# A change to a kernel

A Trainium2 kernel in Tile. Each change is traced through the code before it is run; then its result is given, and at the end why.

## The inputs

From the reference program:

~~~python
kernel_name = 'mk_conv_seq_d2_conv_nhwc96_6575f0'
~~~

The reference program's inputs, by name, type and shape:

~~~text
x: float32 [4, 128, 96, 96]
L0_conv_g_w: float32 [64, 128]
L0_conv_g_b: float32 [64]
L0_conv_theta_w: float32 [64, 128]
L0_conv_theta_b: float32 [64]
L0_conv_phi_w: float32 [64, 128]
L0_conv_phi_b: float32 [64]
L0_conv_W_w: float32 [128, 64]
L0_conv_W_b: float32 [128]
L0_conv_bn_gamma: float32 [128]
L0_conv_bn_beta: float32 [128]
L0_conv_bn_mean: float32 [128]
L0_conv_bn_var: float32 [128]
L1_conv_g_w: float32 [64, 128]
L1_conv_g_b: float32 [64]
L1_conv_theta_w: float32 [64, 128]
L1_conv_theta_b: float32 [64]
L1_conv_phi_w: float32 [64, 128]
L1_conv_phi_b: float32 [64]
L1_conv_W_w: float32 [128, 64]
L1_conv_W_b: float32 [128]
L1_conv_bn_gamma: float32 [128]
L1_conv_bn_beta: float32 [128]
L1_conv_bn_mean: float32 [128]
L1_conv_bn_var: float32 [128]
~~~

## The kernel

This version passes the check below. Parts that the changes do not touch are left out, as marked.

~~~python
from contextlib import ExitStack
import concourse.bass as bass
import concourse.tile as tile
from concourse import mybir
from concourse.bass import ts
from concourse.masks import make_identity
from concourse._compat import with_exitstack
F32 = mybir.dt.float32
I32 = mybir.dt.int32
AF = mybir.ActivationFunctionType
ALU = mybir.AluOpType
AX = mybir.AxisListType
PSUM = bass.MemoryType.PSUM
P = 128
B, C, CI, H, W = 4, 128, 64, 96, 96
HW = H * W
NK = (H // 2) * (W // 2)
QT = 512
NQ = HW // QT
KT = 128
NKT = NK // KT
GT = 6
CC = 4 * W
MC = 384
NMC = NK // MC
BN_EPS = 1e-5
PARAMS = ["g_w", "g_b", "theta_w", "theta_b", "phi_w", "phi_b", "W_w", "W_b",
          "bn_gamma", "bn_beta", "bn_mean", "bn_var"]
PT = 2 * QT
NP = HW // PT
KB = 2
NB = NKT // KB
FIRST = 7
NU = 4
UB = 3
UN = 4 * W
UK = UN // 4
TB = NKT // 2
STEPS = (8, 9, 11, 12, 14, 17, 20, 23)
THETAS = 6
ALONE = (1, 10)
LOADS = (4, 12)
STORE = 3
DRAIN = 15
MIX = 22
FOLDS = (8, 9, 11, 12, 15), (17, 18, 20, 21, 24)
HALVES = (11, 1)
SOON = 8
NORM, PROJECT = (1, 11), (3, 13)
PREPARE = (1, 4, 10)
SQ = 32
EXPS = 5
WARM = (5, 3)
CYCLE = 2 * NB
ORDER = ((0, 0), (1, 0), (0, 1), (2, 0), (1, 1), (3, 0), (2, 1), (3, 1))
# ... lines 56 to 62 stand in the diff
    nc = tc.nc
    const = ctx.enter_context(tc.tile_pool(name="const", bufs=1))
    prep = ctx.enter_context(tc.tile_pool(name="prep", bufs=1))
    xp = ctx.enter_context(tc.tile_pool(name="xp", bufs=3))
    kvp = ctx.enter_context(tc.tile_pool(name="kvp", bufs=2))
    work = ctx.enter_context(tc.tile_pool(name="work", bufs=2))
    rowp = ctx.enter_context(
        tc.tile_pool(name="rowp", bufs=2, space=bass.MemoryType.DRAM)
    )
    ps_sc = ctx.enter_context(tc.tile_pool(name="ps_sc", bufs=2, space=PSUM))
    ps_av = ctx.enter_context(tc.tile_pool(name="ps_av", bufs=1, space=PSUM))
    ps_misc = ctx.enter_context(tc.tile_pool(name="ps_misc", bufs=2, space=PSUM))
    engines = {mybir.EngineType.PE, mybir.EngineType.DVE, mybir.EngineType.Activation,
               mybir.EngineType.SP, mybir.EngineType.Pool}
    ctx.enter_context(tc.manual_schedule(engines=engines))
    ident = const.tile([P, P], F32, name="ident")
    make_identity(nc, ident)
    eps = const.tile([P, 1], F32, name="eps")
    nc.vector.memset(eps, BN_EPS)
    nshift = const.tile([P, 1], F32, name="nshift")
    nc.vector.memset(nshift, -SHIFT)
    ones = const.tile([P, CI], F32, name="ones")
    nc.vector.memset(ones, 1.0)
    extra = len(ORDER) * NP + 1
    notes = const.tile([P, extra + 2, 2], F32, name="notes")
    nc.vector.memset(notes, 0.0)
    square_rows = const.tile([SQ, P], F32, name="square_rows")
    stage = const.tile([P, NK], F32, name="stage")
    pooled = const.tile([P, UB * UK], F32, name="pooled")
    pooled_g = const.tile([P, 2, UB * UK], F32, name="pooled_g")
    sums = [const.tile([P, 2, UN], F32, name=f"sums_{i}") for i in range(2)]
    parts = const.tile([P, SQ], F32, name="parts")
    nc.vector.memset(parts, 1.0)
    limits = const.tile([P, 2], F32, name="limits")
    for i, limit in enumerate((SUM_MAX, 1.0 / SUM_MIN)):
        nc.vector.memset(limits[:, i : i + 1], limit)
    def new_x(b):
        return xp.tile([C, HW], F32, tag="x", name=f"x_{b}")
    third, used = new_x(2), [5 * HW // 6]
    def slice_of(n):
        used[0] += n
        return third[:, used[0] - n : used[0]]
    def load_part(b, xt, i, n):
        src = x[b].rearrange("c h w -> c (h w)")
        nc.sync.dma_start(out=xt[:, ts(i, HW // n)], in_=src[:, ts(i, HW // n)])
# ... lines 108 to 112 left out
    def as_row(src):
        return src.rearrange("(o c) -> o c", o=1)
    def transposed(src, rows, cols, name, ps=None):
        if ps is None:
            ps = ps_misc.tile([P, QT], F32, tag="misc", name=f"{name}_ps")
        nc.tensor.transpose(ps[:cols, :rows], src, ident[:rows, :rows])
        t = const.tile([cols, rows], F32, name=name)
        nc.vector.tensor_copy(t, ps[:cols, :rows])
        return t
    def turned(dst, src):
        squares = [(i, j) for i in range(src.shape[0] // SQ) for j in range(src.shape[1] // SQ)]
        def step(some):
            for i, j in some:
                nc.vector.transpose(dst[ts(j, SQ), ts(i, SQ)], src[ts(i, SQ), ts(j, SQ)])
        return [lambda n=n: step(squares[n : n + 4]) for n in range(0, len(squares), 4)]
    class Layer:
        def __init__(self, l, p):
            self.l, self.p, self.col = l, p, {}
        def load_gphi(self, engines):
            self.gphi_nat = prep.tile([2 * CI, C], F32, tag="gphi_nat", name=f"gphi_nat_{self.l}")
            for i, key in enumerate(("g", "phi")):
# ... lines 134 to 137 left out
        def load_W(self, engine):
            self.W_nat = slice_of(CI)
            engine.dma_start(out=self.W_nat, in_=self.p["W_w"])
            self.g_b = slice_of(CI)
# ... lines 142 to 147 left out
        def make_scale(self):
            self.W_bn = slice_of(CI)
# ... lines 150 to 152 left out
            nc.vector.tensor_scalar(self.W_bn, self.W_nat, self.inv, None, ALU.mult)
# ... lines 154 to 156 left out
        def steps_mixed(self):
# ... lines 158 to 162 left out
            def crossed():
                nc.scalar.copy(m[low, 3, :], theta[high])
                nc.scalar.copy(m[high, 1:3, :], w[low].rearrange("p (i c) -> p i c", i=2))
                nc.scalar.copy(m[high, 5, :], theta[low])
# ... lines 167 to 172 left out
                sub(m[high, 0, :], w[high, g], m[high, 1, :])
            def upper():
                for i in (1, 2):
                    sub(m[high, i, :], m[high, i, :], w[high, phi])
                sub(m[high, 3, :], w[high, g], w[high, phi])
                sub(m[high, 4, :], w[high, g], theta[high])
                sub(m[high, 5, :], m[high, 5, :], theta[high])
            def crossed_again():
                nc.scalar.copy(m[high, 6, :], m[low, 6, :])
                nc.scalar.copy(m[low, 0, :], m[high, 0, :])
            def last():
                add(m[high, 6, :], m[high, 6, :], w[high, phi])
            return [crossed, lower, upper, crossed_again, last]
        def steps_theta(self):
            self.theta = const.tile([C, CI], F32, name=f"thetaT_{self.l}")
            return turned(self.theta, self.theta_nat)
        def steps_W(self):
            W = self.W = const.tile([2 * CI, C], F32, name=f"WT_{self.l}")
            both = lambda: nc.scalar.copy(W[CI:, :], W[:CI, :])
            return [self.make_scale] + turned_later(W[:CI, :], self) + [both, self.make_shift]
        def make_shift(self):
            nc.vector.tensor_mul(self.g_b, self.g_b, self.W_bn)
            through = prep.tile([C, 1], F32, name=f"through_{self.l}")
            nc.vector.tensor_reduce(through, self.g_b, AX.X, ALU.add)
            shift = const.tile([C, 1], F32, name=f"shift_{self.l}")
            nc.vector.tensor_sub(shift, self.col["W_b"], self.col["bn_mean"])
            nc.vector.scalar_tensor_tensor(
                shift, shift, self.inv, self.col["bn_beta"], op0=ALU.mult, op1=ALU.add
            )
            nc.vector.tensor_add(shift, shift, through)
            self.shift = shift
        def split_shift(self):
            self.upper, self.lower = (
                const.tile([C, 1], F32, name=f"shift_{self.l}_{i}") for i in range(2)
            )
            for i, both in enumerate((self.upper, self.lower)):
                for h in range(2):
                    nc.scalar.copy(both[ts(h, CI), :], self.shift[ts(i, CI), :])
    def turned_later(dst, layer):
        made = []
        def step(n):
            if not made:
                made.extend(turned(dst, layer.W_bn))
            made[n]()
# ... lines 217 to 225 stand in the diff
        def own(self, l):
            return ts(l, CI), ts(1 - l, CI)
        def left(self, l):
            return ws[l].W[ts(l, CI), :CI]
        def right(self, l):
            return ws[l].W[ts(l, CI), CI:]
        def squares(self, l):
# ... lines 233 to 243 stand in the diff
                    ps[ts(h, CI), :], lhsT=ones[:CI, :], rhs=self.total[:CI, :],
                    start=True, stop=True,
                )
            nc.vector.reciprocal(self.alpha, ps)
# ... lines 248 to 320 stand in the diff
                self.square, rest, big, rest, op0=ALU.mult, op1=ALU.mult
            )
            nc.vector.tensor_reduce(self.total[:, :1], self.square, AX.X, ALU.add)
            nc.vector.tensor_scalar(
                notes[:, extra, :1], self.total[:, :1], self.own_alpha,
                SUM_MAX / RESIDUAL / big, ALU.mult, ALU.mult,
            )
        def note_growth(self):
            for l, w in enumerate(ws):
                nc.vector.tensor_tensor(self.square, w.B, w.B, op=ALU.mult)
                nc.vector.tensor_reduce(self.total[:, :1], self.square, AX.X, ALU.add)
                nc.vector.tensor_scalar(
# ... lines 333 to 351 stand in the diff
            rows = prep.tile([SQ, C], F32, name=f"rows_{name}")
        nc.vector.memset(rows, 0.0)
        for i, (w, key) in enumerate(wanted):
            n = w.p[key].shape[0]
            engine.dma_start(
                out=rows[i : i + 1, :].rearrange("o (h n) -> o h n", n=n),
                in_=as_row(w.p[key]).unsqueeze(1).to_broadcast([1, C // n, n]),
            )
        def make():
            cols = const.tile([C, SQ], F32, name=f"cols_{name}")
            for step in turned(cols, rows):
                step()
            for i, (w, key) in enumerate(wanted):
                w.col[key] = cols[:, i : i + 1]
        return make
    def two_banks(name):
        return [ps_misc.tile([P, QT], F32, tag="misc", name=f"{name}_{i}") for i in range(2)]
    def crosswise(part, take):
        def half(step):
            for c in range(2):
                for i in range(2):
                    out, lhsT, rhs = part(i, ts(i ^ step, CI), c)
                    nc.tensor.matmul(out, lhsT=lhsT, rhs=rhs, start=step == 0, stop=step == 1)
        return (lambda: half(0)), (lambda: half(1)), take
    class Block:
        def __init__(self, xt, w, store, name):
            self.xt, self.w, self.store, self.name = xt, w, store, name
            self.whole, self.gphi = False, stage
        def begin_keys(self):
            name = self.name
            self.phi = kvp.tile([P, NK], F32, tag="phi", name=f"phi_{name}")
            self.gT = kvp.tile([P, NKT, CI], F32, tag="gT", name=f"gT_{name}")
            self.centre = kvp.tile([P, 1], F32, tag="centre", name=f"centre_{name}")
            if not self.whole:
                self.thetas = rowp.tile([P, HW // 2], F32, tag="thetas", name=f"thetas_{name}")
        def keys_of(self, k, c, h):
            if self.whole:
                return self.phi[ts(h, CI), ts(2 * k + c, CI)]
            plane = h if k < TB else 1 - h
            return self.planes()[ts(h, CI), plane, ts(2 * (k % TB) + c, CI)]
        def planes(self):
            return self.phi.rearrange("p (i n) -> p i n", i=2)
        def chunk(self, k, rows):
            first, height, left, width = ((0, 8, 0, 64), (8, 8, 0, 64), (0, 16, 64, 32))[k % 3]
            first += k // 3 * 16
            pixels = self.xt[rows, :].rearrange("p (h w) -> p h w", w=W)
            return pixels[:, first : first + height, left : left + width]
# ... lines 399 to 406 left out
        def products(self, k, ps, upper=True, lower=True):
# ... lines 408 to 410 left out
            cols = slice(0 if upper else QT // 2, QT if lower else QT // 2)
            for c in range(2):
                nc.tensor.matmul(
                    ps[ts(c, CI), cols], lhsT=self.w.gphi[:, ts(c, CI)],
                    rhs=pixels[:, some, :], start=True, stop=True,
                )
        def banks(self, j):
            name = f"gphi_ps_{self.name}_{j}"
# ... lines 419 to 425 left out
        def pooled(self, j):
            pss = self.banks(j)
            for step in (self.products, self.pool):
                for i in range(2):
                    step(j * KB + i, pss[i])
# ... lines 431 to 440 left out
        def chunks(self, j):
            pss = two_banks(f"gphi_ps_{self.name}_{j}")
# ... lines 443 to 447 left out
            def take():
                for i in range(2):
                    self.pool(j * KB + i, pss[i])
            return crosswise(part, take)
        def centring(self, n):
            centre, gphi = self.centre, self.gphi
            nc.vector.tensor_reduce(centre[CI:, :], gphi[CI:, : n * KT], AX.X, ALU.add)
            nc.vector.tensor_scalar(
                centre[CI:, :], centre[CI:, :], -1.0 / (n * KT), None, ALU.mult
            )
        def centred(self, keys):
            nc.scalar.activation(
                self.phi[CI:, keys], self.gphi[CI:, keys], AF.Identity, bias=self.centre[CI:, :]
            )
        def copied(self, keys):
            nc.scalar.copy(self.phi[:CI, keys], self.phi[CI:, keys])
# ... lines 464 to 466 left out
        def square(self, i, k):
# ... lines 468 to 473 left out
    class Unit:
        def __init__(self, blk, u):
            self.blk, self.u, self.name = blk, u, f"{blk.name}_{u}"
            self.s = stage.rearrange("p (i n) -> p i n", n=UN)
            self.half = sums[1][:CI, :, : UN // 2]
            self.steps = (
# ... lines 480 to 489 left out
        def build(self):
            low, high = slice(0, CI), slice(CI, P)
            one, two = sums
            def load(dst, src):
                return lambda: nc.sync.dma_start(out=dst(), in_=src())
            def add(dst, src):
                return lambda: nc.gpsimd.dma_start(out=dst(), in_=src(), accum_op=ALU.add)
# ... lines 497 to 500 left out
            return [
                (2, load(of(two, high), x(0, low))),
                (3, load(lambda: self.half, lambda: self.pixels(0, high)[:, :, UN // 2 :])),
# ... lines 504 to 517 left out
        def both(self, *some):
            self.pss = two_banks(f"unit_ps_{self.name}")
            self.A, self.B = (ps[:, :UN] for ps in self.pss)
            for c in range(2):
                for bank, (lhsT, rhs) in zip(self.pss, some):
                    nc.tensor.matmul(
                        bank[ts(c, CI), :UN], lhsT=lhsT, rhs=rhs[:, c, :], start=True, stop=True
# ... lines 525 to 537 left out
        def split_rest(self):
            self.part(self.mixed(slice(0, CI), 0), self.half, 1)
        def split_sum(self):
            for i in range(2):
                cols = ts(i, UN // 2)
                nc.scalar.copy(self.s[:, 5, cols], self.pss[i][:, cols])
        def second(self):
# ... lines 545 to 548 left out
            nc.scalar.copy(self.s[:, 4, :], self.A)
        def second_sum(self):
            nc.vector.tensor_add(self.s[:, 3, :], self.s[:, 4, :], self.B)
        def third(self):
# ... lines 553 to 556 left out
            nc.scalar.copy(self.s[:, 1, :], self.A)
        def third_sum(self):
            nc.vector.tensor_add(self.s[:, 5, :], self.s[:, 5, :], self.A)
            nc.vector.tensor_sub(self.s[:, 2, :], self.s[:, 1, :], self.B)
            nc.vector.tensor_add(self.s[:, 3, :], self.s[:, 3, :], self.s[:, 2, :])
        def fourth(self):
# ... lines 563 to 567 left out
            nc.scalar.copy(self.s[:, 0, :], self.A)
        def fourth_sum(self):
            nc.vector.tensor_add(self.s[:, 1, :], self.s[:, 1, :], self.A)
            nc.vector.tensor_add(self.s[:, 5, :], self.s[:, 0, :], self.B)
# ... lines 572 to 576 left out
        def fifth_sum(self):
            nc.vector.tensor_sub(self.s[:, 1, :], self.s[:, 1, :], self.A)
            nc.vector.tensor_sub(self.s[:, 2, :], self.B, self.s[:, 2, :])
            nc.vector.tensor_sub(self.s[:, 0, :], self.s[:, 0, :], self.B)
# ... lines 581 to 586 left out
        def sixth_sum(self):
            bias = self.blk.w.col["theta_b"]
            nc.vector.tensor_add(self.s[:, 2, :], self.s[:, 2, :], self.B)
            nc.vector.scalar_tensor_tensor(
                self.s[:, 3, :], self.A, bias, self.s[:, 1, :], op0=ALU.add, op1=ALU.subtract
            )
            nc.vector.tensor_sub(self.s[:, 4, :], self.s[:, 4, :], self.A)
# ... lines 594 to 601 left out
        def seventh_sum(self):
            bias = self.blk.w.col["theta_b"]
            for i, ps in ((1, self.B), (4, self.A)):
# ... lines 605 to 611 left out
        def eighth_sum(self):
            nc.vector.tensor_sub(self.s[:, 4, :], self.s[:, 4, :], self.A)
            nc.vector.tensor_sub(self.s[:, 0, :], self.s[:, 0, :], self.A)
            nc.vector.tensor_add(self.s[:, 0, :], self.s[:, 0, :], self.B)
# ... lines 616 to 618 left out
        def pool(self, side, j, i):
            to = pooled if side else pooled_g[:, self.u % 2, :]
            nc.vector.tensor_reduce(
                to[:, ts(j, UK)].rearrange("p (h w) -> p h w", w=W // 2),
# ... lines 623 to 626 left out
        def pools(self):
# ... lines 628 to 631 left out
            ] + (
                [(23, lambda: self.square(0)), (24, lambda: self.square(1))] if self.u % 2 else []
            ) + ([(23, self.centring), (26, self.spread)] if self.u == 0 else [(24, self.spread)])
        def centring(self):
            centre = self.blk.centre
            nc.vector.tensor_reduce(centre[:CI, :], pooled[:CI, :], AX.X, ALU.add)
            nc.vector.tensor_scalar(
                centre[:CI, :], centre[:CI, :], -1.0 / (UB * UK), None, ALU.mult
            )
        def spread(self):
            src = pooled.rearrange("p (b k) -> p b k", k=32)
            planes = self.blk.planes().rearrange("p i (t k) -> p i t k", k=KT)
            if self.u == 0:
                nc.scalar.copy(self.blk.centre[CI:, :], self.blk.centre[:CI, :])
            dst = planes[:, :, :, ts(self.u, 32)]
            nc.scalar.activation(dst[:, 0], src, AF.Identity, bias=self.blk.centre)
            for h in range(2):
                nc.scalar.copy(dst[ts(1 - h, CI), 1], dst[ts(h, CI), 0])
# ... lines 650 to 658 left out
        def take_mix(self):
            self.mixed_g = stage[:, 2 * UN : 2 * UN + 2 * UB * UK]
            for side in range(2):
                nc.scalar.copy(
                    self.mixed_g[:, ts(side, UB * UK)], self.pss[side][:, : UB * UK]
                )
        def square(self, c):
            src = self.mixed_g[ts(c, CI), :].rearrange("p (b k) -> p b k", k=32)
            for i in range(CI // 32):
                nc.vector.transpose(
                    self.blk.gT[ts(self.u - 1 + c, 32), :, ts(i, 32)], src[ts(i, 32)]
                )
    class Pair:
        def __init__(self, blk, p, number):
            self.blk, self.p, self.number = blk, p, number
            self.name = f"{blk.name}_{p}"
            self.es = {}
            self.last = number == len(ORDER) * NP - 1
            self.folded = not blk.whole and number < late
        def weights(self, h, c):
            rows = ts(h, CI)
            if self.blk.whole:
                return self.blk.w.W[rows, ts(c, CI)]
            return self.blk.w.B[rows, :] if c else ident[rows, rows]
        def runs(self, full):
            if self.blk.whole:
# ... lines 685 to 695 left out
        def theta_alone(self):
# ... lines 697 to 705 left out
            def take():
                self.take_theta(pss[0])
                nc.vector.tensor_add(self.th, self.th, pss[1])
            return make, take
        def take_theta(self, ps):
            if self.number == 2:
                self.th = slice_of(QT)
            else:
                self.th = work.tile([P, QT], F32, tag="theta", name=f"theta_{self.name}", bufs=2)
            nc.scalar.activation(self.th, ps, AF.Identity, bias=self.blk.w.col["theta_b"])
        def scores(self, k, rowwise=False):
            ps = ps_sc.tile([P, PT], F32, tag="sc", name=f"sc_{self.name}_{k}")
# ... lines 718 to 723 left out
            e = work.tile([P, PT], F32, tag="exp", name=f"exp_{self.name}_{k}", bufs=EXPS)
# ... lines 725 to 733 left out
        def values(self, k):
# ... lines 735 to 744 left out
            if k == NKT - 1 and not self.last:
                self.halves = work.tile([P, PT], F32, tag="halves", name=f"halves_{self.name}")
                nc.scalar.copy(self.halves, self.av)
        def last_denominators(self):
            n = QT // 2
            self.rc = self.sum[:, :QT]
            own, other = self.rc[:, :n], self.rc[:, n:]
            den = ps_sc.tile([P, PT], F32, tag="sc", name="den_last_ps")[:, :n]
            for part in (self.sum, self.es[NKT - 1]):
                for i in range(2):
                    for h in range(2):
                        nc.tensor.matmul(
                            den[ts(2 * h + i, SQ), :], lhsT=ones[:, :SQ],
# ... lines 758 to 760 left out
            for k in range(n // P):
                nc.vector.reciprocal(own[:, ts(k, P)], den[:, ts(k, P)])
            nc.vector.tensor_reduce(notes[:, self.number, :1], den, AX.X, ALU.add)
            for k in range(n // P):
                cols = ts(k, P)
                nc.scalar.activation(
                    other[:, cols], own[:, cols], AF.Identity,
                    accum_out=notes[:, self.number + k, 1:],
                )
                for h in range(2):
                    even, odd = (slice(q * SQ, (q + 1) * SQ) for q in (2 * h, 2 * h + 1))
                    nc.scalar.copy(other[even, cols], own[odd, cols])
                    nc.gpsimd.tensor_copy(own[odd, cols], own[even, cols])
        def folds(self):
# ... lines 775 to 800 left out
            def turn():
                turned, m = self.turned[:, :n], n // SQ
                nc.vector.transpose(turned, folded())
                nc.vector.tensor_reduce(
                    parts[:, :m], turned.rearrange("p (b k) -> p b k", k=SQ), AX.X, ALU.add
                )
                both = work.tile([P, 2, SQ], F32, tag="both", name=f"both_{self.name}", bufs=1)
                nc.vector.transpose(both[:, 0, :], parts)
                nc.vector.reciprocal(both[:, 1, :], both[:, 0, :])
                nc.vector.tensor_reduce(notes[:, self.number, :], both, AX.X, ALU.add)
                self.rc = self.halves[:, QT:]
                row = rowp.tile([2, QT], F32, tag="row", name=f"row_{self.name}")
# ... lines 813 to 825 left out
        def turn(self, h):
# ... lines 827 to 831 left out
            nc.vector.tensor_reduce(
                parts[:, ts(h, QT // SQ)],
                self.turned.rearrange("p (b k) -> p b k", k=SQ), AX.X, ALU.add,
            )
        def invert(self):
            four = square_rows.rearrange("p (k q) -> p k q", q=SQ)
            both = work.tile([P, 2, SQ], F32, tag="both", name=f"both_{self.name}", bufs=1)[:SQ]
            for k in range(P // SQ):
                nc.vector.transpose(four[:, k, :], parts[ts(k, SQ), :])
            nc.vector.tensor_reduce(
                both[:, 0, :], four.rearrange("p k q -> p q k"), AX.X, ALU.add
            )
            nc.vector.reciprocal(both[:, 1, :], both[:, 0, :])
            nc.vector.tensor_reduce(notes[:SQ, self.number, :], both, AX.X, ALU.add)
# ... lines 846 to 863 left out
        def multiply(self):
            self.pss = two_banks(f"W_ps_{self.name}")
            n = QT // 2
            if self.folded:
                for c in range(2):
                    for h in range(2):
                        nc.tensor.matmul(
                            self.pss[h][ts(c, CI), :n], lhsT=self.blk.w.B[ts(h, CI), :],
# ... lines 872 to 880 left out
        def add_top(self):
            here, top = self.runs(self.blk.xt), self.halves[:, QT:]
            nc.scalar.activation(top, self.y, AF.Identity, bias=self.blk.w.upper)
# ... lines 884 to 887 left out
        def add(self):
            here = self.runs(self.blk.xt)
            w, n = self.blk.w, QT // 2
            if self.folded:
                for h in range(2):
                    nc.scalar.activation(
                        self.y[:, ts(h, n)], self.pss[h][:, :n], AF.Identity, bias=w.lower
# ... lines 895 to 901 left out
            elif self.number < late:
                for h in range(2):
                    nc.scalar.activation(
                        self.halves[:, ts(h, QT)], self.pss[h], AF.Identity,
# ... lines 906 to 921 left out
        def finish(self, check, result):
# ... lines 923 to 935 left out
            nc.tensor.matmul(
                pss[1][1][:, :n], lhsT=ident, rhs=part(self.blk.xt, 1)[:, 1, :],
# ... lines 938 to 950 left out
            for i in range(2):
                here = part(self.blk.xt, i)
                for h in range(2):
                    dst, ps = here[:, h, :], pss[i][h][:, :n]
                    if i and h:
                        nc.scalar.activation(dst, ps, AF.Identity, bias=self.blk.w.shift)
# ... lines 957 to 961 left out
    def thetas(both):
        pss = two_banks(f"theta_ps_{both[0].name}")
# ... lines 964 to 969 left out
        def take():
            for i in range(2):
                both[i].take_theta(pss[i])
        return crosswise(part, take)
    ws = [Layer(l, p) for l, p in enumerate(layers)]
    ws[0].load_gphi((nc.scalar, nc.sync))
    xs = {0: load_x(0, 12)}
    ws[0].load_theta(nc.scalar)
    first_cols = columns(
        [(ws[0], "theta_b"), (ws[0], "bn_var"), (ws[1], "bn_var")], "first", nc.scalar,
# ... lines 980 to 982 left out
    rest = ("bn_gamma", "bn_beta", "bn_mean", "W_b")
    other_cols = columns(
        [(w, key) for w in ws for key in rest] + [(ws[1], "theta_b")], "other", nc.sync
    )
    for w in ws:
        w.load_W(nc.sync)
    blocks = []
    for b, l in ORDER:
        store = out[b].rearrange("c h w -> c (h w)") if l else None
        blocks.append(Block(None, ws[l], store, f"{b}_{l}"))
    def set_x(n):
        blocks[n].xt = xs[ORDER[n][0]]
    def begin(n):
        blocks[n].begin_keys()
    late = len(blocks) * NP - 2
    blocks[0].whole = True
    pairs = [Pair(blk, p, n * NP + p) for n, blk in enumerate(blocks) for p in range(NP)]
    total = len(pairs) * NB
    warm = ps_av.tile([P, PT], F32, tag="av", name="warm_ps")
    def busy(n):
        for i in range(n):
            nc.tensor.matmul(warm[:, :P], lhsT=ident, rhs=ident, start=True, stop=True)
    set_x(0)
    begin(0)
    b0 = blocks[0]
    busy(WARM[0])
    ws[0].make_gphi()
    for step in ws[0].steps_theta():
        step()
# ... lines 1012 to 1015 left out
    for j in range(1, FIRST):
# ... lines 1017 to 1029 left out
        for i, k in {2: [(0, 0)], 3: [(0, 1)], 4: [(0, 2)], 5: [(0, 3)], 6: [(1, 0), (1, 1)]}.get(j, []):
            b0.square(i, k)
        if j == 1:
            for w in ws:
# ... lines 1034 to 1036 left out
    after = {8: [other_cols]}
    def then(t, step):
        after[t] = after.get(t, []) + [step]
    fold = Fold()
# ... lines 1041 to 1045 left out
    def parts_of(w, what, times):
        for i, t in enumerate(times):
            then(t, lambda i=i: part(w, what, i))
    for i, step in enumerate(ws[0].steps_mixed()):
        then(3 + i, step)
    parts_of(ws[0], "W", (9, 9, 10, 12, 17))
    parts_of(ws[1], "W", (9, 10, 11, 13, 28))
    then(9, lambda: ws[1].load_gphi((nc.sync, nc.sync)))
    then(9, lambda: ws[1].load_theta(nc.sync))
    for l in range(2):
        then(12 + l, lambda l=l: fold.squares(l))
        then(38 + l, ws[l].split_shift)
    slow = [CYCLE + i // len(PREPARE) * CYCLE + PREPARE[i % len(PREPARE)] for i in range(11)]
    parts_of(ws[1], "gphi", slow[:4])
    parts_of(ws[1], "theta", slow[4:6])
    parts_of(ws[1], "mixed", slow[6:])
    keys = {3 * j: (0, FIRST + j) for j in range(NB - FIRST)}
    squares = {0: [(1, 2)], 1: [(1, 3)], 5: [(2, k) for k in range(4)]}
    stages, tails, mixes, units = {}, {}, {}, {}
    def later(t, step):
        tails.setdefault(t, []).append(step)
    for n in range(1, len(blocks)):
        first = (n - 1) * NP * NB // CYCLE * CYCLE
        later(first, lambda n=n: set_x(n))
        later(first + STEPS[3], lambda n=n: begin(n))
        for u in range(NU):
            unit, cycle = Unit(blocks[n], u), first + u * CYCLE
            units[n, u] = unit
            for i, t in enumerate(STEPS):
                assert cycle + t not in stages
                stages[cycle + t] = (unit, i)
            for i, step in unit.build() + unit.pools():
                later(cycle + i, step)
    for n in range(1, len(blocks)):
        for u in (1, 3):
            mixes[(n - 1) * NP * NB // CYCLE * CYCLE + u * CYCLE + MIX] = (n, u)
    loads = {
        2 * CYCLE + 7 + (i + i // 5) // 2 * CYCLE + i % 2 * 7: (2, i) for i in range(6)
    } | {
        14 * CYCLE + 14 + (i + 1) // 2 * CYCLE - i % 2 * 7: (3, i) for i in range(6)
    }
    ends = {
        1: (1,), total - 3: (NKT - 8,), total - 2: (NKT - 7,), total - 1: (NKT - 6, NKT - 5),
        total: range(NKT - 4, NKT),
    }
    def is_free(t):
        q, s = 2 * (t // CYCLE), t % CYCLE
        return not (
            t in stages or t in mixes or t in keys or t - 1 in keys or t in (THETAS, THETAS + 1)
# ... lines 1095 to 1108 stand in the diff
    for t in range(total + 1):
        q, s = 2 * (t // CYCLE), t % CYCLE
        even, odd = pairs[q : q + 2] if t < total else (None, None)
        first, second, take = None, *pending
        pending = (None, None)
        if t == 1:
            first = lambda: pairs[0].values(0)
        unit, stage_of = stages.get(t, (None, None))
        assert unit is None or (t not in keys and second is None)
        if t in keys:
            n, i = keys[t]
            first, *pending = blocks[n].chunks(i)
        elif unit:
            first, take = unit.steps[stage_of]
            second = unit.split_rest if stage_of == 0 else None
        elif t in mixes:
            second, take = units[mixes[t]].mix, units[mixes[t]].take_mix
        elif t == THETAS:
            first, *pending = thetas(pairs[1:3])
        elif 0 < q < NP - 1 and s in ALONE:
            second, take = pairs[q + 1 + ALONE.index(s)].theta_alone()
        elif t == total - 1:
            second, take = even.multiply, even.add
        elif gone and s in PROJECT:
            pair = gone[PROJECT.index(s)]
            second, take = pair.multiply, pair.add
# ... lines 1135 to 1140 stand in the diff
            if s == 0 and q:
                gone = pairs[q - 2 : q]
            if s == 0 and q < late:
                for pair, at in zip((even, odd), FOLDS):
                    for i, step in zip(at, pair.folds()):
                        later(t + i, step)
            for i, at in enumerate(LOADS):
                if s == at and NP - 1 <= q < len(pairs) - 1 - i:
                    pairs[q + 1 + i].load_theta()
            if q == late and s == DRAIN:
                nc.gpsimd.drain()
            if t in loads:
                b, i = loads[t]
                if i == 0:
                    xs[b] = third if b == 2 else new_x(b)
                load_part(b, xs[b], i, 6)
        for i in range(KB):
            if t < total:
                pairs[now].scores(j * KB + i, rowwise=stage_of == 0 and i == 1)
            if i == 0 and first:
                first()
        if second:
            second()
        for i in range(KB):
            if t < total:
                pairs[now].add_up(j * KB + i)
            if i == (stage_of == 0) and take:
                take()
        if t < 2:
            b0.batch(FIRST - 2 + t)
        if t - 2 in keys and t < NB:
            b0.batch(keys[t - 2][1])
        if t:
            before, j = divmod(t - 1, NB)
            for k in ends.get(t, range(j * KB, (j + 1) * KB)):
                pairs[before].values(k)
        if t < total:
            for i, pair in enumerate(gone):
                if s == NORM[i]:
                    pair.normalise()
                if s == NORM[i] + 1 and pair.folded:
                    pair.add_top()
            for i, pair in enumerate((even, gone[1] if gone else None)):
                if pair is None:
# ... lines 1185 to 1194 left out
        if closes.get(t):
            closes[t]()
        if t == total - 1:
            odd.last_denominators()
        for i, k in squares.get(t, []):
            b0.square(i, k)
        for step in tails.pop(t, []):
            step()
        for step in after.pop(t, []):
            step()
    assert not after and not tails
    good = const.tile([P, 2], F32, name="good")
    def check():
        ps = ps_sc.tile([P, PT], F32, tag="sc", name="good_ps")[:1, :1]
        nc.vector.tensor_reduce(good, notes.rearrange("p n w -> p w n"), AX.X, ALU.add)
        nc.vector.tensor_tensor(good, good, limits, op=ALU.is_le)
        for i in range(2):
            nc.tensor.matmul(
                ps, lhsT=ones[:, :1], rhs=good[:, i : i + 1], start=i == 0, stop=i == 1
# ... lines 1214 to 1219 left out
def general_blocks(ctx: ExitStack, tc: tile.TileContext, x: bass.AP, layers, out: bass.AP):
    nc = tc.nc
    const = ctx.enter_context(tc.tile_pool(name="const", bufs=1))
    prep = ctx.enter_context(tc.tile_pool(name="prep", bufs=2))
# ... lines 1224 to 1226 left out
    work = ctx.enter_context(tc.tile_pool(name="work", bufs=3))
# ... lines 1228 to 1231 left out
    ident = const.tile([P, P], F32, name="ident")
    make_identity(nc, ident)
    eps = const.tile([P, 1], F32, name="eps")
    nc.vector.memset(eps, BN_EPS)
    def load_x(b):
        xt = xp.tile([C, HW], F32, tag="x", name=f"x_{b}")
        src = x[b].rearrange("c h w -> c (h w)")
        n = 6
        for i in range(n):
            nc.gpsimd.dma_start(out=xt[:, ts(i, HW // n)], in_=src[:, ts(i, HW // n)])
        return xt
    def as_column(src):
        return src.rearrange("(c o) -> c o", o=1)
    def column(src, name):
        t = const.tile([src.shape[0], 1], F32, name=name)
        nc.gpsimd.dma_start(out=t, in_=as_column(src))
        return t
    def transposed(src, rows, cols, name):
        ps = ps_misc.tile([P, QT], F32, tag="misc", name=f"{name}_ps")
        nc.tensor.transpose(ps[:cols, :rows], src, ident[:rows, :rows])
        t = const.tile([cols, rows], F32, name=name)
        nc.vector.tensor_copy(t, ps[:cols, :rows])
        return t
    def load_layer(l, p):
        w = {}
        for name, pair in (("theta", ("theta", "theta")), ("gphi", ("g", "phi"))):
            nat = prep.tile([2 * CI, C], F32, tag="wnat", name=f"{name}_nat_{l}")
            bias = const.tile([2 * CI, 1], F32, name=f"{name}_b_{l}")
            for i, key in enumerate(pair):
# ... lines 1261 to 1276 left out
        nc.vector.scalar_tensor_tensor(shift, shift, inv, beta, op0=ALU.mult, op1=ALU.add)
# ... lines 1278 to 1280 left out
        W_bn = prep.tile([C, CI], F32, tag="Wbn", name=f"W_bn_{l}")
        nc.vector.tensor_scalar(W_bn, W_nat, inv, None, ALU.mult)
        w["W"] = transposed(W_bn, C, CI, f"WT_{l}")
        return w
    def keys_and_values(xt, w, name):
# ... lines 1286 to 1290 left out
        def pooled(r):
            ps = ps_sc.tile([P, QT], F32, tag="sc", name=f"gphi_ps_{name}_{r}")
# ... lines 1293 to 1295 left out
            full = work.tile([P, CC], F32, tag="full", name=f"full_{name}_{r}")
            nc.scalar.activation(full, ps[:, :CC], AF.Identity, bias=w["gphi_b"])
            half = work.tile([P, CC // 2], F32, tag="half", name=f"half_{name}_{r}")
            fv = full.rearrange("p (n d) -> p n d", d=2)
            nc.vector.tensor_max(half, fv[:, :, 0], fv[:, :, 1])
            hv = half.rearrange("p (h d w) -> p h d w", d=2, w=W // 2)
# ... lines 1302 to 1306 left out
        def spread(i):
            keys = ts(i, GT * KT)
            nc.scalar.copy(phi1[:CI, keys], gphi[CI:, keys])
            ps = ps_max.tile([P, QT], F32, tag="mx", name=f"gT_ps_{name}_{i}")
            for j in range(GT):
                nc.tensor.transpose(
                    ps[:, ts(j, CI)], gphi[:CI, ts(i * GT + j, KT)], ident[:CI, :CI]
# ... lines 1314 to 1318 left out
        per = GT * KT * 4 // CC
# ... lines 1320 to 1325 left out
    def stage1(xt, w, phis, name):
# ... lines 1327 to 1329 left out
        def theta():
            ps = ps_misc.tile([P, QT], F32, tag="misc", name=f"theta_ps_{name}")
            nc.tensor.matmul(ps, lhsT=w["theta"], rhs=xt, start=True, stop=True)
            nc.scalar.activation(th, ps, AF.Identity, bias=w["theta_b"])
        def pair(a, c):
            pss = []
            for h in range(2):
                ps = ps_max.tile([P, QT], F32, tag="mx", name=f"max_ps_{name}_{a}_{c + h}")
# ... lines 1338 to 1345 left out
            for h in range(2):
                nc.vector.tensor_reduce(
                    mx[:, a, c + h : c + h + 1], pss[h][:, :MC], AX.X, ALU.max
                )
        def negmax():
            nc.vector.tensor_reduce(nm, mx, AX.X, ALU.max, negate=True)
        def row():
            ps = ps_misc.tile([P, QT], F32, tag="misc", name=f"m_ps_{name}")
            for a in range(QT // P):
                nc.tensor.transpose(ps[:1, ts(a, P)], nm[:, a : a + 1], ident)
            nc.scalar.copy(th[CI : CI + 1, :], ps[:1, :])
        steps = {0: theta}
        n = 2
        for a in range(QT // P):
            for c in range(0, NMC, 2):
                steps[n] = lambda a=a, c=c: pair(a, c)
                n += 1
        steps[n] = negmax
        steps[n + 2] = row
        return th, steps
    def finish(av, xt, w, dst, store, name):
# ... lines 1367 to 1380 left out
        steps = {i: (lambda i=i: recip(i)) for i in range(QT // P)}
        steps[QT // P] = norm
        steps[QT // P + 2] = project
        return steps
    def run(steps):
        for s in sorted(steps):
            steps[s]()
    def stage2(th, phi1, gT, hooks, name):
        av = ps_av.tile([P, QT], F32, tag="av", name=f"av_{name}")
        es = {}
        def scores(k):
            ps = ps_sc.tile([P, QT], F32, tag="sc", name=f"sc_{name}_{k}")
# ... lines 1393 to 1395 left out
            e = work.tile([P, QT], F32, tag="exp", name=f"exp_{name}_{k}", bufs=4)
# ... lines 1397 to 1399 left out
        for k in range(NKT):
            if k + 1 < NKT:
                scores(k + 1)
            for steps in hooks:
                if k in steps:
                    steps[k]()
            nc.tensor.matmul(
                av, lhsT=gT[:, k, :], rhs=es.pop(k), start=(k == 0), stop=(k == NKT - 1)
            )
        return av
    def block(xt, w, yt, store, name):
        gphi, phi1, gT = keys_and_values(xt, w, name)
        phis = (phi1, gphi)
        th, first = stage1(xt[:, ts(0, QT)], w, phis, f"{name}_0")
        run(first)
        ending = {}
        for i in range(NQ):
            tag = f"{name}_{i}"
            hooks = [ending]
            nxt = None
            if i + 1 < NQ:
                nxt, steps = stage1(xt[:, ts(i + 1, QT)], w, phis, f"{name}_{i + 1}")
                hooks.append(steps)
            av = stage2(th, phi1, gT, hooks, tag)
            if yt is not None:
                dst, to = yt[:, ts(i, QT)], None
            else:
                dst = work.tile([C, QT], F32, tag="out", name=f"out_{tag}")
                to = store[:, ts(i, QT)]
            ending = finish(av, xt[:, ts(i, QT)], w, dst, to, tag)
# ... lines 1430 to 1432 left out
    ws = [load_layer(l, p) for l, p in enumerate(layers)]
    for b in range(B):
        nxt = load_x(b + 1) if b + 1 < B else None
        yt = yp.tile([C, HW], F32, tag="y1", name=f"y1_{b}")
        block(xt, ws[0], yt, None, f"{b}_0")
        block(yt, ws[1], None, out[b].rearrange("c h w -> c (h w)"), f"{b}_1")
# ... lines 1439 to 1447 left out
_OUTS = [((B, C, H, W), "float32")]
def kernel(**inputs):
# ... lines 1450 to 1461 left out
    for i, (shape, dtype) in enumerate(_OUTS):
# ... lines 1463 to 1470 left out
~~~

## The check

Each version is built for the chip and then run in the instruction-level simulator with its race detector on. The run must end, and the outputs must be finite and agree with the reference within bounds. A version can fail by a data race, a semaphore race, a deadlock, NaN or inf, wrong values, a read of memory that it has not written, or a refusal by the build. The simulator fills memory that was never written with NaN and refuses most reads of bytes that still belong to an earlier tile. Tile gives a tile its slot at its first write; tiles of one tag take their slots in the order in which the code first writes them, while other ready work may be reordered; a deadlock over slots is found when the kernel is built. The race detector takes semaphore waits and drains, with what follows from them, as order. Queue order serves between TensorE's matmuls and transposes, except in the row-tile case below; on another engine it does not order a compute instruction's write after an earlier compute instruction's read, whatever the distance. It also counts as data races, when nothing orders them, two engines on one PSUM bank and 32-partition quadrant, reads included; two matmuls from different row tiles of one tiling mode into one bank and quadrant; and two Pool instructions in which different Q7 cores both read or both write the same 16 partitions, the cores being counted from each operand's start partition. A wait on an engine's compute instruction covers its earlier compute instructions. Most reads of SBUF or PSUM bytes last written under another tensor's name are refused, padding included.

## Change 1, to the kernel above

~~~diff
--- before.py
+++ after.py
@@ -56,7 +56,7 @@
 SHIFT = 35.0
 SUM_MIN, SUM_MAX = 1e-20, 1e30
 NEWTON, NEWTON_LOW = 14, 2.0**-20
-NEWTONS = (16, 18, 22, 25, 34, 36, 43, 52, 54, 58, 61, 70, 72, 79, 82, 88, 90)
+NEWTONS = (16, 18, 22, 25, 34, 36, 43, 52, 54, 58, 61, 70, 72, 79, 82, 88, 90, 94)
 RESIDUAL, GROWTH = 4e-12, 16384.0
 @with_exitstack
 def shifted_blocks(ctx: ExitStack, tc: tile.TileContext, x: bass.AP, layers, out: bass.AP, flag):
@@ -217,9 +217,12 @@
         return [lambda n=n: step(n) for n in range(2)]
     class Fold:
         def __init__(self):
-            self.X = [slice_of(CI) for _ in range(2)]
-            self.V, self.rest, self.square = (slice_of(CI) for _ in range(3))
-            self.B = [slice_of(CI) for _ in range(2)]
+            self.X, self.B = (
+                slice_of(2 * CI).rearrange("p (l c) -> p l c", l=2) for _ in range(2)
+            )
+            self.V, self.rest, self.square, self.eye = (slice_of(CI) for _ in range(4))
+            for h in range(2):
+                nc.scalar.copy(self.eye[ts(h, CI), :], ident[ts(h, CI), ts(h, CI)])
             self.alpha, self.own_alpha, self.total = slice_of(2), slice_of(1), slice_of(2)
             for l, w in enumerate(ws):
                 w.B = const.tile([P, CI], F32, name=f"BT_{l}")
@@ -233,11 +236,10 @@
             A = ws[l].W_bn[:CI, :]
             nc.vector.tensor_tensor(self.square[:CI, :], A, A, op=ALU.mult)
             nc.vector.tensor_reduce(self.total[:CI, l : l + 1], self.square[:CI, :], AX.X, ALU.add)
-            nc.scalar.copy(self.X[l][ts(1 - l, CI), :], A)
+            nc.scalar.copy(self.X[ts(1 - l, CI), l, :], A)
         def begin(self, name):
             self.pss = two_banks(f"fold_ps_{name}")
         def scale(self):
-            self.begin("scale")
             ps = self.pss[0][:, :2]
             for h in range(2):
                 nc.tensor.matmul(
@@ -248,73 +250,64 @@
         def init(self):
             for l in range(2):
                 own, other = self.own(l)
-                for rows, src in ((own, self.left(l)), (other, self.X[l][other, :])):
+                for rows, src in ((own, self.left(l)), (other, self.X[other, l, :])):
                     nc.scalar.activation(
-                        self.X[l][rows, :], src, AF.Identity, scale=self.alpha[rows, l : l + 1]
+                        self.X[rows, l, :], src, AF.Identity, scale=self.alpha[rows, l : l + 1]
                     )
                 nc.scalar.copy(self.own_alpha[own, :], self.alpha[own, l : l + 1])
-        def half(self, k):
+        def half(self):
+            ps = self.pss[1][:, :CI]
+            for l in range(2):
+                own, other = self.own(l)
+                nc.tensor.matmul(
+                    ps[other, :], lhsT=self.left(l), rhs=self.X[own, l, :], start=True, stop=True
+                )
+            nc.scalar.activation(self.V, ps, AF.Identity, scale=-0.5)
+            nc.vector.tensor_add(self.V, self.V, self.eye)
+        def whole(self, c):
             def step():
-                self.begin(f"half_{k}")
-                for l in range(2):
-                    own, other = self.own(l)
-                    nc.tensor.matmul(
-                        self.pss[l][other, :CI], lhsT=self.left(l), rhs=self.X[l][own, :],
-                        start=True, stop=True,
-                    )
-                for l in range(2):
-                    own, other = self.own(l)
-                    nc.vector.scalar_tensor_tensor(
-                        self.V[other, :], self.pss[l][other, :CI], -0.5, ident[other, other],
-                        op0=ALU.mult, op1=ALU.add,
-                    )
-            return step
-        def whole(self, k, c):
-            def step():
-                self.begin(f"whole_{k}")
-                cols = ts(1, CI)
+                ps = self.pss[0][:, : 2 * CI]
                 for first in range(2):
                     for l in range(2):
                         own, other = self.own(l)
-                        Xt, V = self.X[l][other, :], self.V[other, :]
+                        Xt, V = self.X[other, l, :], self.V[other, :]
                         rows, lhsT, rhs = ((own, Xt, V), (other, V, Xt))[first]
                         nc.tensor.matmul(
-                            self.pss[1 - l][rows, cols], lhsT=lhsT, rhs=rhs, start=True, stop=True
+                            ps[rows, ts(l, CI)], lhsT=lhsT, rhs=rhs, start=True, stop=True
                         )
-                for l in range(2):
-                    nc.scalar.activation(
-                        self.X[l], self.pss[1 - l][:, cols], AF.Identity, scale=2.0 * c
-                    )
+                nc.scalar.activation(
+                    self.X, ps.rearrange("p (l c) -> p l c", l=2), AF.Identity, scale=2.0 * c
+                )
             return step
-        def product(self, name, rhs, take):
-            def step():
-                self.begin(name)
-                for l in range(2):
-                    own = ts(l, CI)
-                    nc.tensor.matmul(
-                        self.pss[l][:CI, :CI], lhsT=self.X[l][own, :], rhs=rhs(l),
-                        start=True, stop=True,
-                    )
-                for l in range(2):
-                    take(l, self.pss[l][:CI, :CI])
-            return step
+        def product(self, bank, rhs, to):
+            ps = self.pss[bank][:CI, : 2 * CI]
+            for l in range(2):
+                nc.tensor.matmul(
+                    ps[:, ts(l, CI)], lhsT=self.X[ts(l, CI), l, :], rhs=rhs(l),
+                    start=True, stop=True,
+                )
+            nc.scalar.copy(to, ps.rearrange("p (l c) -> p l c", l=2))
+        def first(self):
+            self.product(1, self.right, self.B[:CI])
         def residual(self):
-            self.begin("residual")
-            cols = ts(1, CI)
+            ps = self.pss[0][:, :CI]
             for l, w in enumerate(ws):
                 nc.tensor.matmul(
-                    self.pss[l][ts(l, CI), cols], lhsT=w.W_bn[:CI, :], rhs=self.B[l][:CI, :],
+                    ps[ts(l, CI), :], lhsT=w.W_bn[:CI, :], rhs=self.B[:CI, l, :],
                     start=True, stop=True,
                 )
+            nc.scalar.activation(self.rest, ps, AF.Identity, scale=-1.0)
             for l in range(2):
                 own = ts(l, CI)
-                nc.vector.tensor_sub(self.rest[own, :], self.right(l), self.pss[l][own, cols])
-        def first(self, l, ps):
-            nc.scalar.copy(self.B[l][:CI, :], ps)
-        def mended(self, l, ps):
-            nc.vector.tensor_add(self.B[l][:CI, :], self.B[l][:CI, :], ps)
-            for h in range(2):
-                nc.scalar.copy(ws[l].B[ts(h, CI), :], self.B[l][:CI, :])
+                nc.vector.tensor_add(self.rest[own, :], self.rest[own, :], self.right(l))
+        def mended(self):
+            more = self.X[:CI]
+            self.product(0, lambda l: self.rest[ts(l, CI), :], more)
+            nc.vector.tensor_add(self.B[:CI], self.B[:CI], more)
+        def keep(self):
+            for l, w in enumerate(ws):
+                for h in range(2):
+                    nc.scalar.copy(w.B[ts(h, CI), :], self.B[:CI, l, :])
         def note(self):
             rest, big = self.rest, 2.0**40
             nc.vector.scalar_tensor_tensor(
@@ -333,19 +326,15 @@
                     notes[:, extra + l, 1:], self.total[:, :1], 1.0 / SUM_MIN / GROWTH, None, ALU.mult
                 )
         def steps(self):
-            low, todo = NEWTON_LOW, []
+            low, todo = NEWTON_LOW, [self.half]
             for k in range(NEWTON):
                 c = 2.0 / (1.0 + low * (2.0 - low))
                 low *= c * (2.0 - low)
-                todo += [self.half(k), self.whole(k, c)]
-            rest = lambda l: self.rest[ts(l, CI), :]
-            todo += [self.product("first", self.right, self.first), self.residual]
-            todo += [self.product("mended", rest, self.mended), self.residual]
-            return todo
+                todo += [self.whole(c), self.half if k + 1 < NEWTON else self.first]
+            return todo + [self.residual, None, self.mended, self.keep, self.residual]
         def together(self):
-            self.begin("together")
             nc.tensor.matmul(
-                self.pss[0][:1, :1], lhsT=ones[:, :1], rhs=ones[:, :1], start=True, stop=True
+                self.pss[1][:1, :1], lhsT=ones[:, :1], rhs=ones[:, :1], start=True, stop=True
             )
     def columns(wanted, name, engine, rows=None):
         if rows is None:
@@ -1095,14 +1084,11 @@
             or (0 < q < NP - 1 and s in ALONE) or (q and s in PROJECT)
         )
     firsts, closes = {15: fold.scale}, {15: fold.init}
-    todo = [None] + fold.steps()
+    todo = [None] + fold.steps() + [fold.together]
     for t in NEWTONS:
         assert is_free(t) and t not in firsts
-        firsts[t], closes[t] = todo.pop(0), todo.pop(0) if todo else None
+        firsts[t], closes[t] = todo.pop(0), todo.pop(0)
     assert not todo and t < (NP + 2) * NB + 3
-    while not is_free(t + 1):
-        t += 1
-    firsts[t + 1] = fold.together
     then(t + 2, fold.note)
     then(t + 3, fold.note_growth)
     gone, pending = [], (None, None)
@@ -1135,6 +1121,7 @@
             later(t + STORE, pair.put)
         if t in firsts:
             assert first is None and second is None
+            fold.begin(t)
             first = firsts[t]
         if t < total:
             now, j = divmod(t, NB)
~~~

### Trace

1. Hunks in order.
- `NEWTONS` gains the slot 94, 18 entries.
- `Fold.__init__`: `X` and `B` become one `[P, 2, 64]` slice each of `third`; a new slice `eye` is written by two ScalarE copies from `ident`.
- `squares` writes `X[ts(1 - l, CI), l, :]`; `scale` loses its `begin`.
- `init` is re-indexed. `half`, `whole`, `product`, `residual` lose `begin`, put both layers into one bank, and read it on ScalarE. `mended` uses `X[:CI]` as scratch; `keep` is new.
- `steps` gets a new list; `together` writes `pss[1]` without `begin`.
- `todo` gains `fold.together`; the search for a free slot goes.
- The main loop calls `fold.begin(t)` whenever `t in firsts`: two tiles of tag `misc` in `ps_misc`, `bufs=2`.

2. Space in `third`. Old: 128 + 192 + 128 = 448 columns. New: 128 + 128 + 256 = 512. `used` starts at 5·9216/6 = 7680, leaving 1536. Printed uses: `W_nat`, `g_b`, `W_bn` for two layers 384, Fold 512 + 5, `theta` of pair 2 512. The sum is 1413, under 1536. Lines 980 to 982 and others are left out and may add slices.

3. Does the list fit the slots? `steps` has 1 + 2·14 + 5 = 34 entries; with the leading `None` and `together`, 36 = 2·18. The pairs (first, close): t=16 (None, half); t=18 to 72, thirteen slots of (whole, half); t=79 (whole 13, `first`); t=82 (residual, None); t=88 (mended, keep); t=90 and t=94 remain for check. Counting again: entries 0,1 at 16; entries 2 to 29 are fourteen pairs at 18, 22, 25, 34, 36, 43, 52, 54, 58, 61, 70, 72, 79, 82; entries 30,31 (residual, None) at 88; (mended, keep) at 90; (residual, together) at 94. So (whole 13, `first`) falls at t=82, correcting the count above.

4. Asserts. NKT = 18, NB = 9, NP = 9, CYCLE = 18. The bound is 11·9 + 3 = 102 > 94. For t=94: q = 10, s = 4. `stages` hold offsets 8, 9, 11, ... 23 from multiples of 18; 94 − 90 = 4 and 94 − 72 = 22 are not among them. `mixes`: n=1 gives 40, 76; n=2 has first = 72, giving 112, 148. s = 4 is not in `PROJECT` (3, 13). One line of `is_free` is left out; the printed ones leave 94 free.

5. `fold.begin(16)` with `firsts[16] = None`: `half` at the close writes only `pss[1]`; `pss[0]` is never written and takes no slot. At t=15 `scale` writes only `pss[0]`, at 88 `residual` only `pss[0]`, at 90 `mended` only `pss[0]` (`keep` touches no PSUM). The old `scale` and `together` already left one of two tiles unwritten; how slots are picked after that is not stated, and a tile released by its last reader frees its slot. Each fold tile is written and read within one t, so at most two `misc` tiles are live if nothing pending spans the slot; `assert first is None and second is None` covers pending halves. No slot cycle follows from these lines.

6. `half`. For l=0, own = 0:64, other = 64:128: `lhsT=self.left(0)` and `rhs=X[0:64, 0, :]` start at partition 0, output `ps[64:128]`. For l=1 the operands start at partition 64, output `ps[0:64]`. Two row tiles, one bank, but quadrants 2,3 against 0,1; the detector's rule needs the same bank and quadrant. `V` is written whole by `nc.scalar.activation(self.V, ps, ..., scale=-0.5)`, then `tensor_add(self.V, self.V, self.eye)` gives I − 0.5·AX as before. `eye` is written on both halves in `__init__`, under the name of `third`. All 128 partitions of `ps` are written before the read.

7. `whole`, one bank `pss[0]`, four matmuls in issue order:
- first=0, l=0: `rows = own` = 0:64, operands `Xt = X[64:128, 0]`, `V[64:128]`, row tile 64, columns 0:64.
- first=0, l=1: rows 64:128, operands at partition 0, row tile 0, columns 64:128.
- first=1, l=0: `rows = other` = 64:128, row tile 64, columns 0:64.
- first=1, l=1: rows 0:64, row tile 0, columns 64:128.
The second and third are neighbours on TensorE: row tile 0 and row tile 64, both into quadrants 2,3 of one bank. The first and fourth share quadrants 0,1 from row tiles 64 and 0. The old code wrote `self.pss[1 - l]`, so each bank saw a single row tile. All four are 64×64 operands, one tiling mode.

8. Is there a wait between them? They write disjoint columns and none reads another's result, so no data dependency links them. The Trainium skill, page "PSUM — Partial Sum Buffer", states that different row tiles may not access one bank at the same time, that software must synchronise them, and that such writes into one bank and quadrant raise the collision error. Tile gives two TensorE instructions on one tile queue order only, and the check does not accept queue order across row tiles. No printed line between these matmuls is a drain or a wait. The first occurrence is `firsts[18]`, and the pair conflicts on every schedule.

9. `product`: `ps = pss[bank][:CI, :128]`; l=0 has `lhsT = X[0:64, 0]`, l=1 has `lhsT = X[64:128, 1]`, both writing partitions 0:64 of one bank. Again row tiles 0 and 64 on quadrants 0,1, back to back, at t=82 and t=90. It is the same conflict, met later.

10. `residual`: both matmuls take `W_bn[:CI]` and `B[:CI, l]`, row tile 0, outputs on separate halves; no conflict. `rest = −ps + right(l)` equals the old subtraction, and both SBUF inputs start at partition `own`.

11. `mended` writes `X[:CI]` after both matmuls have read `X`; Tile orders the copy behind them through `ps`. `X` is not read again as an inverse. `B[:CI]` is written by `first` at 82 before `residual` at 88 reads it. The `start=True` flags clear bits, not data, and nothing accumulates, so the values stand.

12. `keep` writes `w.B` at t=90, close. Pairs of block 1 start at number 9; pair 9 is in `gone` from t=90 and projects at s=13, t=103. `note` runs at 96, after `rest` at 94. `w.B` is written ahead of its first printed reader.

13. Weighing. The asserts, space and slot counts give no refusal or deadlock on the printed lines, and the arithmetic matches the old version. The conflict in `whole` between row tiles 0 and 64 on one bank and quadrant is certain and comes first, at t=18; the one in `product` follows at t=82. The forecast is a data race of the PSUM bank kind.

Verdict before the run: it fails with a data race (chance of passing: 17 in 100).

### Result

The version failed with a data race.

~~~text
PsumBankConflict: PSUM bank conflict (core 0): PE WRITE(fold_ps_18_0_957) and the earlier PE WRITE(fold_ps_18_0_957) both use PSUM bank 6, partitions 64-95, and nothing orders them: the earlier instruction is PE instruction #379 and engine PE is only synchronized with PE instructions through #361. PSUM collision: two Tensor Engine matmuls from different row tiles (stationary operands at SBUF partitions 0 and 64, tiling mode 64x64) write the same PSUM bank quadrant (partitions 64-127 and 64-127) without ordering. The PE array runs different row tiles of one tiling mode concurrently; on trn2 this is NRT error 1004 (PSUM_COLLISION) at 4 or more fp32 columns per matmul and silently wrong sums at 1-2 columns.
Prior Instruction I-967 :  PE Matmult out=[dt.float32@fold_ps_18_0_957_set+32832:[[512, 64], [1, 64]]] in=[dt.float32@x_2_111_set+8192:[[9216, 64], [1, 64]], dt.float32@x_2_111_set+8000:[[9216, 64], [1, 64]]] start_tensor_calc=True stop_tensor_calc=True tile_size=(64, 64) tile_position=(0, 64) 
Current Instruction I-968 :  PE Matmult out=[dt.float32@fold_ps_18_0_957_set+32768:[[512, 64], [1, 64]]] in=[dt.float32@x_2_111_set+597760:[[9216, 64], [1, 64]], dt.float32@x_2_111_set+598016:[[9216, 64], [1, 64]]] start_tensor_calc=True stop_tensor_calc=True tile_size=(64, 64) tile_position=(64, 64) 
~~~

## Trying a fix

Step 7 found it: I-967 is `first=0, l=1`, row tile 0, and I-968 is `first=1, l=0`, row tile 64, both on partitions 64-127 of `fold_ps_18_0_957`. A repair needs one bank per layer; step 9's `product` can instead separate the layers by quadrant.

~~~diff
--- before.py
+++ after.py
@@ -267,5 +267,4 @@
         def whole(self, c):
             def step():
-                ps = self.pss[0][:, : 2 * CI]
                 for first in range(2):
                     for l in range(2):
@@ -274,18 +273,20 @@
                         rows, lhsT, rhs = ((own, Xt, V), (other, V, Xt))[first]
                         nc.tensor.matmul(
-                            ps[rows, ts(l, CI)], lhsT=lhsT, rhs=rhs, start=True, stop=True
+                            self.pss[l][rows, :CI], lhsT=lhsT, rhs=rhs, start=True, stop=True
                         )
-                nc.scalar.activation(
-                    self.X, ps.rearrange("p (l c) -> p l c", l=2), AF.Identity, scale=2.0 * c
-                )
+                for l in range(2):
+                    nc.scalar.activation(
+                        self.X[:, l, :], self.pss[l][:, :CI], AF.Identity, scale=2.0 * c
+                    )
             return step
         def product(self, bank, rhs, to):
-            ps = self.pss[bank][:CI, : 2 * CI]
+            ps = self.pss[bank][:, :CI]
             for l in range(2):
                 nc.tensor.matmul(
-                    ps[:, ts(l, CI)], lhsT=self.X[ts(l, CI), l, :], rhs=rhs(l),
+                    ps[ts(l, CI), :], lhsT=self.X[ts(l, CI), l, :], rhs=rhs(l),
                     start=True, stop=True,
                 )
-            nc.scalar.copy(to, ps.rearrange("p (l c) -> p l c", l=2))
+            for l in range(2):
+                nc.scalar.copy(to[:, l, :], ps[ts(l, CI), :])
         def first(self):
             self.product(1, self.right, self.B[:CI])
~~~

In `whole`, `pss[0]` sees only row tile 64 and `pss[1]` only row tile 0; `product` keeps its row tiles in different quadrants. The closing `half` or `first` reuses `pss[1]`, but its matmul from row tile 64 reads the `X` that ScalarE writes after layer 1's matmuls, so a wait orders it. `pss[1]` is now held from `whole` to the close; a left-out `misc` user between could deadlock, though none is printed at these slots. Chance of passing: 85 in 100.

The patched version passed the check.

The run confirms that `whole` and `product` no longer collide and that the outputs agree; the patched version was not run on a chip. The patch cures the fault, giving up the single ScalarE read of both layers in `whole` and `product`. `product`'s hunk was not tested alone. "A repair needs one bank per layer" is too strong: within `whole`, one bank per value of `first` would also separate the row tiles by quadrant.

## Why change 1 failed

The Trainium skill, page "PSUM — Partial Sum Buffer", gives the deciding rule: matmuls from different row tiles must not write one bank and quadrant at once, even at disjoint columns. Before the change `self.pss[1 - l]` gave each bank in `whole` one row tile only. A chip would be harmed: these matmuls write 64 fp32 columns, and the same page reports error 1004 from 4 columns up.

The trace in hindsight. Steps 7 and 8 decided it. Step 3 first listed "t=79 (whole 13, `first`); t=82 (residual, None)"; the true slots are 82 and 88, as it corrected itself. Its first count also gave thirteen slots from t=18 to 72, where there are twelve, and put (mended, keep) at 88 instead of 90. The second fault of step 9, in `product`, was not run on its own; the patched version puts its two layers in different quadrants. Step 4 was wrong that a line of `is_free` is left out: the function is printed whole, its last condition standing at the head of the diff hunk at line 1095, and it leaves 94 free. Step 5 overstated that each fold tile is written and read within one t: `together` writes `pss[1]` at t=94 and no printed line reads it. The first run settles the build questions of steps 2 and 5, which rested on left-out slices and unstated slot picking: the build passed. Step 11's values were run to the end in the patched version, where the outputs agree with the reference.

To carry over. When a change merges matmul outputs from two PSUM tiles into one bank, list each matmul's operand start partition and output quadrants. Two row tiles of one tiling mode on the same bank and quadrant need separate banks, separate quadrants, or a wait or an explicit drain between them, even at disjoint columns.
